# A change to a kernel

A Trainium2 kernel in raw Bass. Each change is traced through the code before it is run; then its result is given, and at the end why.

## The inputs

The reference program's inputs, by name, type and shape:

~~~text
x: float32 [3327, 64]
adj: float32 [3327, 3327]
L0_gnn_W: float32 [128, 64]
L0_gnn_b: float32 [64]
L1_gnn_t: float32 [1]
L1_gnn_B: float32 [64, 64]
L1_gnn_W1: float32 [65, 128]
L1_gnn_b1: float32 [128]
L1_gnn_W2: float32 [128, 64]
L1_gnn_b2: float32 [64]
L2_gnn_weight: float32 [64, 64]
L2_gnn_bias: float32 [64]
L3_gnn_weight: float32 [64, 64]
L3_gnn_bias: float32 [64]
~~~

## The kernel

This version passes the check below. Parts that the changes do not touch are left out, as marked.

~~~python
import concourse.bass as bass
from concourse import mybir
from contextlib import ExitStack
N = 3327
D = 64
HID = 128
P = 128
NB = 26
NP = NB * P
NC = NB // 2
CW = 2 * P
TURNS = 7
KN = 6
NW = D + 1
SPL = 3 * D
EXB = 38
UB = (8, 6)
UO = (0, 8)
UT = (2, 8)
HORIZON = 100
EDGE = 16384.0
MIN_NORM = 1e-15
LN_FLOOR = 2.0 ** -63
TANH_CLIP = 1.0 - 168 * 2.0 ** -24
EPS = 1e-05
L2_EPS = 1e-12
NORM_FLOOR = 2.0 ** -22
def gnn_stack(nc, x, adj_cols, adj_mask, w_self, w_neigh, b0, t1, bt1, w11, b11, w12, b12,
              w_hyp, b_hyp, w_dec, b_dec, out):
    fp32, bf16, i16 = mybir.dt.float32, mybir.dt.bfloat16, mybir.dt.int16
    ALU, ACT = mybir.AluOpType, mybir.ActivationFunctionType
    AX = mybir.AxisListType.X
    ctx = ExitStack()
    with ctx:
        cursor = [(nc.sbuf_base + 63) // 64 * 64]
        def place(name, shape, dt=fp32):
            n = 1
            for s in shape[1:]:
                n *= s
            at = cursor[0]
            cursor[0] = at + (n * mybir.dt.size(dt) + 31) // 32 * 32
            return nc.alloc_sbuf_tensor_at(name, shape, dt, offset=at)
        def sem(name):
            return ctx.enter_context(nc.semaphore(name))
        ident = place("ident", [P, P])
        counts = place("counts", [P, NB, NB], bf16)
        deg = place("deg", [P, NB])
        base = place("base", [P, NB, D])
# ... lines 49 to 84 left out
        zero_row = place("zero_row", [1, 512], bf16)
        ident16 = place("ident16", [P, P], bf16)
        order = place("order", [P, P], bf16)
        row_quad = place("row_quad", [P, 2, 4, D])
# ... lines 89 to 97 left out
        UW = [n * P for n in UB]
# ... lines 99 to 113 left out
        behind3 = cursor[0]
        adj4 = [place("adj4_0", [P, NB * CW], bf16)]
        assert cursor[0] <= nc.sbuf_usable_end, cursor
        cursor[0] = late
        adj4.append(place("adj4_1", [P, NB * CW], bf16))
        w_exp = [place(f"w_exp{k}", [P, NB, CW], i16) for k in range(2)]
        o_buf = place("o_buf", [P, 2, 2, D])
# ... lines 121 to 125 left out
        lo = ctx.enter_context(nc.psum_tensor("lo", [P, 2048], fp32))
        hi = ctx.enter_context(nc.psum_tensor("hi", [P, 2048], fp32))
        agg = lo[:, :].rearrange("p (b n) -> p b n", b=4)
        tp = hi[:, 0:512]
        mm = hi[:, 512:1024]
        ux = hi[:, 1024:1536].rearrange("p (b n) -> p b n", b=2)
        one = hi[:, 1536:2048]
        ux_bank = hi[:, 1024:1536]
        side_ps = [b.rearrange("p (b k n) -> p b k n", b=2, k=2) for b in (tp, mm)]
        dist_ps = hi[:, 0:1024]
        turn_ps = hi[:, 1024:2048].rearrange("p (k n) -> p k n", k=2)
        exp_ps = [hi[:, 0:1024], hi[:, 1024:2048]]
        def acc_at(j):
            return j * 72 + j // 7 * 8
# ... lines 140 to 183 left out
        dist_ready = sem("dist_ready")
        apart = sem("apart")
        prod_ready = sem("prod_ready")
        inv_ready = sem("inv_ready")
# ... lines 188 to 207 left out
        tanh3_ready = sem("tanh3_ready")
        adj4_loaded = [sem(f"adj4_loaded{k}") for k in range(2)]
        exps_made = [sem(f"exps_made{k}") for k in range(2)]
        exps_read = [sem(f"exps_read{k}") for k in range(2)]
# ... lines 212 to 215 left out
            def __init__(self, eng, s):
                self.eng, self.s, self.n, self.base = eng, s, 0, 0
            def __call__(self, ins):
                ins.then_inc(self.s, 1)
                self.n += 1
                self.eng.wait_ge(self.s, self.base + self.n)
            def go(self, ins):
                ins.then_inc(self.s, 1)
                self.n += 1
            def turn(self, start, index, steps):
                self.base, self.n = start + index * steps, 0
        def each_pair(eng, body):
            body(0, 0)
            body(1, 1)
            with eng.Fori(2, NC - 1, 2) as c:
                body(c, 0)
                body(c + 1, 1)
            body(NC - 1, 0)
        UNITS = 4 * NC
        QUADS = [(j, min(4, NB - j)) for j in range(0, NB, 4)]
        NQ = len(QUADS)
        NORMS_AT = NC - NQ
        GROUP = [(j, min(4, NB - j)) for j in range(0, NB, 4)]
        GROUPS = ((len(GROUP) + 1) // 2, len(GROUP) // 2)
        W_SHIFT = 128.0 * HORIZON - EDGE
        def wide(v, n=D):
            return v.unsqueeze(2).broadcast_to([P, v.shape[1], n])
        def pair(t, c):
            return t[:, bass.ds(2 * c, 2)]
# ... lines 245 to 266 left out
            def load_mask(i, r, u, s):
                if not isinstance(s, int) or s >= 1:
                    sp.wait_ge(tr_ready, 2 * (4 * s + 2 * r + u) - 6)
                    sp.wait_ge(dir_ready[u], 2 * s + r - 1)
                at = u * (UW[0] + 6 * P)
                sp.dma_start(mask[u][r][:, :], adj_mask[i, :, at:at + UW[u] + 6 * P]) \
                    .then_inc(mask_loaded[u][r], 16)
# ... lines 274 to 280 left out
            def send(c, q):
                sp.wait_ge(out_made, c + 1)
                sp.dma_start(pair(out, c), o_buf[:, q]).then_inc(out_sent[q], 16)
# ... lines 284 to 287 left out
        def _(pool):
            def load_adj(c, q):
                pool.dma_start(adj[:, c], adj_cols[c]).then_inc(adj_loaded[q], 16)
# ... lines 291 to 300 left out
            def next_adj(c, q):
                pool.wait_ge(adj_loaded[q], (c // 2) * 16)
                load_adj(c, q)
# ... lines 304 to 310 left out
            def residual(c):
                pool.wait_ge(ux_copied, c + 1)
                xb, u, parts, x2 = ux_in[:, :, 0:D], ux_in[:, :, D:2 * D], pair(xb_spl, c), pair(base, c)
                step.go(pool.tensor_copy(parts[:, :, 0:D], xb))
                step(pool.tensor_tensor(x2, xb, wide(deg[:, bass.ds(2 * c, 2)]), ALU.mult))
                step.go(pool.tensor_tensor(xb, xb, parts[:, :, 0:D], ALU.subtract))
                step(pool.tensor_tensor(x2, x_in[:, c % 3], x2, ALU.subtract))
                step(pool.tensor_copy(parts[:, :, D:2 * D], xb))
                step(pool.tensor_tensor(parts[:, :, 2 * D:SPL], xb, parts[:, :, D:2 * D], ALU.subtract))
                pool.tensor_tensor(x2, x2, u, ALU.add).then_inc(base_ready, 1)
            for c in range(NC):
                residual(c)
            pool.wait_ge(agg_ready, NC)
            step(pool.memset(ident16[:, :], 0.0))
            pool.affine_select(out=ident16[:, :], in_=ident16[:, :], compare_op=ALU.not_equal, fill=1.0,
                               base=0, pattern=[[-1, P]], channel_multiplier=1).then_inc(late_made, 1)
            step(pool.memset(order[:, :], 0.0))
# ... lines 328 to 336 left out
            def split_rows(c):
                pool.wait_ge(h2_ready, c + 1)
                v, rest, got = pair(h2, c), rows[:, :, 0:D], pair(parts, c)
                part = [got[:, :, k * D:(k + 1) * D] for k in range(TURNS)]
                step(pool.tensor_copy(part[5], v))
                step(pool.tensor_tensor(rest, v, part[5], ALU.subtract))
                step(pool.tensor_copy(part[6], rest))
                pool.tensor_tensor(part[4], rest, part[6], ALU.subtract).then_inc(parts_ready, 1)
                pool.wait_ge(parts_ready, c + 1)
# ... lines 346 to 351 left out
            def norm(t, k):
                if not isinstance(t, int) or t >= 2:
                    pool.wait_ge(atanh_ready, t - 1)
                pool.wait_ge(inv_ready, t + 1)
                pool.tensor_tensor(nrm[k % 2][:, :], dist[k % 2][:, :], gain[k][:, :], ALU.mult).then_inc(nrm_ready, 1)
            def twice_atanh(t, k):
                u = k % 2
                pool.wait_ge(logs_ready, t + 1)
                pool.tensor_tensor(atanh[u][:, :], atanh[u][:, :], nrm[u][:, :], ALU.subtract) \
                    .then_inc(atanh_ready, 1)
            def masked(s, r):
                t = 4 * s + 2 * r
                pool.wait_ge(gain_ready, t + 1)
                pool.wait_ge(mask_loaded[0][r], 16 * s + 16)
                if not isinstance(t, int) or t >= 2:
                    pool.wait_ge(dir_used, t - 1)
                pool.tensor_tensor(p_dir[0][:, :], gain[2 * r][:, :], mask[0][r][:, 0:UW[0]], ALU.mult) \
                    .then_inc(dir_ready[0], 1)
            def units(s):
                for k in range(4):
                    t = 4 * s + k
                    if not isinstance(t, int) or t >= 1:
                        norm(t - 1, (k - 1) % 4)
                    if not isinstance(t, int) or t >= 2:
                        twice_atanh(t - 2, (k - 2) % 4)
                    if k == 1 and (not isinstance(s, int) or s >= 1):
                        masked(s - 1, 1)
                    elif k == 3:
                        masked(s, 0)
            def load_adj4(c, q):
                pool.dma_start(adj4[q][:, :], adj_cols[c]).then_inc(adj4_loaded[q], 16)
            load_adj4(0, 0)
            units(0)
            with pool.Fori(1, NC) as s:
                units(s)
            norm(UNITS - 1, 3)
            twice_atanh(UNITS - 2, 2)
            masked(NC - 1, 1)
            twice_atanh(UNITS - 1, 3)
            pool.wait_ge(tr_used, UNITS)
            load_adj4(1, 1)
            step(pool.memset(later[:, :, :], 0.0))
# ... lines 394 to 399 left out
            def next_adj4(c, q):
                pool.wait_ge(exps_made[0], GROUPS[0] * (c - 1))
                pool.wait_ge(exps_made[1], GROUPS[1] * (c - 1))
                load_adj4(c, q)
# ... lines 404 to 408 left out
        def _(act):
            step = Chain(act, act_step)
            def root(n, dst, src):
                act.wait_ge(var_ready, n + 1)
                act.activation(dst, src, ACT.Sqrt).then_inc(root_ready, 1)
            def deviation(n, dst, src):
                act.wait_ge(var_ready, n + 1)
                act.activation(dst, src, ACT.Sqrt, scale=1.0 / D, bias=EPS).then_inc(root_ready, 1)
# ... lines 417 to 419 left out
            def copy_hT(c):
                act.wait_ge(turned, NQ + c + 1)
                act.activation(hT[0:D, :], tp[0:D, 0:CW], ACT.Copy).then_inc(hT_ready, 1)
            for i, (j, n) in enumerate(QUADS):
                act.wait_ge(turned, i + 1)
                if i >= 2:
                    act.wait_ge(z_ready, i - 1)
                act.activation(hT4[0:D, i % 2, 0:n * P], (tp, ux_bank)[i % 2][0:D, 0:n * P], ACT.Copy) \
                    .then_inc(hT_ready, 1)
            for k in range(NC + 1):
# ... lines 430 to 444 left out
            AHEAD = NC - 4
            def copy_parts(c):
                act.wait_ge(parts_ready, c + 1)
                got = pair(parts, c)
                for to, part in ((2, 5), (0, 6)):
                    ins = act.activation(got[:, :, to * D:(to + 2) * D].rearrange("p b (k d) -> p b k d", k=2),
                                         got[:, :, part * D:(part + 1) * D].unsqueeze(2)
                                         .broadcast_to([P, 2, 2, D]), ACT.Copy)
                ins.then_inc(parts_copied, 1)
# ... lines 454 to 457 left out
            def copy_own(c):
                act.wait_ge(parts_turned, c + 1)
                act.activation(pair(own, c).rearrange("p b k n -> p b (k n)"),
                               agg[:, c % 2 * 2:c % 2 * 2 + 2, 0:3 * P], ACT.Copy, scale=-2.0).then_inc(own_copied, 1)
            def copy_far_n(k):
                j, n = QUADS[k]
                act.wait_ge(norms_turned, k + 1)
                act.activation(far_n[:, j * P:(j + n) * P], ux_bank[0:KN, 0:n * P], ACT.Copy) \
                    .then_inc(far_n_copied, 1)
# ... lines 467 to 479 left out
            def inverse(t, k):
                act.wait_ge(prod_ready, t + 1)
                step(act.activation(gain[k][:, :], gain[k][:, :], ACT.Ln, bias=LN_FLOOR))
                act.activation(gain[k][:, :], gain[k][:, :], ACT.Exp, scale=-0.5).then_inc(inv_ready, 1)
            def logs(t, k):
                u = k % 2
                act.wait_ge(nrm_ready, t + 1)
                step(act.activation(nrm[u][:, :], nrm[u][:, :], ACT.Relu, scale=-1.0, bias=TANH_CLIP))
                if not isinstance(t, int) or t >= 2:
                    act.wait_ge(gain_ready, t - 1)
                act.activation(atanh[u][:, :], nrm[u][:, :], ACT.Ln, scale=-1.0, bias=1.0 + TANH_CLIP)
                act.activation(nrm[u][:, :], nrm[u][:, :], ACT.Ln, bias=1.0 - TANH_CLIP).then_inc(logs_ready, 1)
            def units(s):
                for r in range(2):
                    for u in range(2):
                        k = 2 * r + u
                        t = 4 * s + k
                        step.turn(act3, t, 2)
                        if isinstance(t, int) and t == 0:
                            step.n = 1
                        inverse(t, k)
                        if not isinstance(t, int) or t >= 1:
                            logs(t - 1, (k - 1) % 4)
            act3 = step.n - 1
            units(0)
            with act.Fori(1, NC) as s:
                units(s)
            step.turn(act3, UNITS, 2)
            step.n = 0
            logs(UNITS - 1, 3)
            def copy_feat(i):
                w = QUADS[i % NQ][1] * P
                act.wait_ge(quad_turned, i + 1)
                if i >= 2:
                    act.wait_ge(lin_ready, i - 1)
                act.activation(featT[:, i % 2, 0:w], (tp, ux_bank)[i % 2][0:D, 0:w], ACT.Copy) \
                    .then_inc(feat_ready, 1)
            for k, (j, n) in enumerate(QUADS):
                act.wait_ge(counts_turned, k + 1)
                act.activation(countsT[:, j * P:(j + n) * P], agg[0:NB, k % 2, 0:n * P], ACT.Copy) \
                    .then_inc(counts_copied, 1)
            for i in range(NQ):
                copy_feat(i)
            root(3 * NC + 1, pn[:, 6, :], pn[:, 5, :])
            act.wait_ge(nv_ready, 1)
            act.activation(pn[:, 7, :], pn[:, 6, :], ACT.Tanh).then_inc(tanh3_ready, 1)
            def group_weights(c, q, g):
                (j, n), k = GROUP[g], g % 2
                act.wait_ge(exps_made[k], GROUPS[k] * c + g // 2 + 1)
                if g == 0 and (not isinstance(c, int) or c >= 2):
                    act.wait_ge(agg_ready, 2 * NC + c - 1)
                act.activation(w_exp[q][:, j:j + n, :].rearrange("p j n -> p (j n)"),
                               exp_ps[k][:, 0:n * CW], ACT.Relu, bias=W_SHIFT).then_inc(exps_read[k], 1)
            for g in range(len(GROUP)):
                group_weights(0, 0, g)
            deviation(3 * NC + 2, pn[:, 2, :], pn[:, 3, :])
            for i in range(NQ, 2 * NQ):
                copy_feat(i)
            def weights(c, q):
                for g in range(0, len(GROUP), 2):
                    group_weights(c, q, g)
            weights(1, 1)
            with act.Fori(2, NC - 1, 2) as c:
                weights(c, 0)
                weights(c + 1, 1)
            weights(NC - 1, 0)
        @block.tensor
        def _(pe):
            pe.wait_ge(weights_loaded, 160)
            pe.wait_ge(consts_made, 2)
            pe.wait_ge(rows_made, 5)
            pe.matmul(one[:, 0:1], t_rows, t_one[:, :], start=True, stop=True).then_inc(bias_ps_ready, 1)
            def turn_pair(c):
                pe.wait_ge(h_ready, NQ + c + 1)
                pe.wait_ge(hT_ready, NQ + c)
                for b in range(2):
                    ins = pe.matmul(tp[0:D, b * P:(b + 1) * P], t_c[:, b, :], ident[:, :], start=True, stop=True)
                ins.then_inc(turned, 1)
            def turn_first(i):
                pe.wait_ge(h_ready, i + 1)
                if i >= 2:
                    pe.wait_ge(hT_ready, i - 1)
                for m in range(QUADS[i][1]):
                    ins = pe.transpose((tp, ux_bank)[i % 2][0:D, m * P:(m + 1) * P], h_quad[:, i % 2, m, :],
                                       ident[:, :])
                ins.then_inc(turned, 1)
            pe.wait_ge(bias_ready, 1)
            turn_first(0)
            for i in range(NQ):
                if i + 1 < NQ:
                    turn_first(i + 1)
                pe.wait_ge(hT_ready, i + 1)
                if i >= 2:
                    pe.wait_ge(z_split, i - 1)
                for m in range(QUADS[i][1]):
                    ins = pe.matmul((mm, one)[i % 2][:, m * P:(m + 1) * P], hT4[:, i % 2, m * P:(m + 1) * P],
                                    w0[:, :], start=True, stop=True)
                ins.then_inc(z_ready, 1)
            def gather(c, b, n, terms, width, first=0, last=NB):
                if b == 0 and first == 0 and n >= 2:
                    pe.wait_ge(agg_read, n - 1)
                for j in range(first, last):
                    ins = pe.matmul(agg[:, n % 2 * 2 + b, 0:width],
                                    adj[:, c, j * CW + b * P:j * CW + (b + 1) * P],
                                    terms[:, j, 0:width], start=(j == 0), stop=(j == NB - 1))
                if b == 1 and last == NB:
                    ins.then_inc(agg_ready, 1)
            EARLY = NC - 3
            pe.wait_ge(z_split, NQ)
            for k in range(NC + 2):
                c = k - 2
                if c >= 0:
                    turn_pair(c)
                if k < NC:
                    pe.wait_ge(adj_loaded[k % 2], (k // 2 + 1) * 16)
                    gather(k, 0, k, z_spl, SPL + NB)
                else:
                    pe.wait_ge(base_ready, EARLY)
                    gather(k - NC, 0, k, xb_spl, SPL, 0, 2 * EARLY)
                if c >= 0:
                    pe.wait_ge(hT_ready, NQ + c + 1)
                    if c >= 1:
                        pe.wait_ge(ux_copied, c)
                        pe.wait_ge(tanh_ready, c)
                    pe.matmul(mm[:, 0:CW], w1h[:, :], hT[0:D, :], start=True, stop=True).then_inc(hid_ready, 1)
                    for b in range(2):
                        pe.matmul(ux[:, b, 0:2 * D], hT[:, b * P:(b + 1) * P], w1u[:, :], start=b == 0, stop=False,
                                  skip_group_check=True)
                if k < NC:
                    gather(k, 1, k, z_spl, SPL + NB)
                else:
                    gather(k - NC, 1, k, xb_spl, SPL, 0, 2 * EARLY)
                if c >= 0:
                    pe.wait_ge(tanh_ready, c + 1)
                    for b in range(2):
                        ins = pe.matmul(ux[:, b, D:2 * D], hidT[:, b * P:(b + 1) * P], w1o[:, :],
                                        start=False, stop=b == 1, skip_group_check=True)
                    ins.then_inc(ux_ready, 1)
            pe.wait_ge(base_ready, NC)
            for c in range(NC):
                for b in range(2):
                    gather(c, b, NC + c, xb_spl, SPL, 2 * EARLY if c < 2 else 0)
            pe.wait_ge(late_made, 3)
            pe.wait_ge(agg_read, 2 * NC)
            def distances(s, r, u):
                t = 4 * s + 2 * r + u
                if t >= 1:
                    pe.wait_ge(apart, t)
                i = 2 * s + r
                for k, (w, v) in enumerate(((own[:, i, 0, :], far12), (own[:, i, 1, :], far12),
                                            (own[:, i, 2, :], far31), (own_n[:, i * P:(i + 1) * P], far_n))):
                    for at in range(0, UW[u], 512):
                        n = min(512, UW[u] - at)
                        col = s * CW + UO[u] * P + at
                        ins = pe.matmul(dist_ps[:, at:at + n], w, v[:, col:col + n], start=k == 0, stop=k == 3)
                ins.then_inc(dist_ready, 1)
            def turn_norms(k):
                j, n = QUADS[k]
                pe.wait_ge(norms_ready, 1)
                if k >= 1:
                    pe.wait_ge(far_n_copied, k)
                    pe.wait_ge(own_n_copied, k)
                for first, bank in ((0, ux_bank), (3, one)):
                    for m in range(n):
                        ins = pe.matmul(bank[0:KN, m * P:(m + 1) * P], norms[:, j + m, first:first + KN],
                                        ident16[:, :], start=True, stop=True)
                ins.then_inc(norms_turned, 1)
            for c in range(NC):
                pe.wait_ge(parts_ready, c + 1)
                pe.wait_ge(parts_copied, c + 1)
                if c >= 2:
                    pe.wait_ge(own_copied, c - 1)
                    pe.wait_ge(far_copied, c - 1)
                for b in range(2):
                    i = 2 * c + b
                    for k, first in enumerate((0, 2, 3)):
                        pe.matmul(agg[:, c % 2 * 2 + b, k * P:(k + 1) * P],
                                  parts[:, i, first * D:first * D + P], ident16[:, :], start=True, stop=True)
                    for k, first in enumerate((5, 4)):
                        ins = pe.matmul(side_ps[c % 2][:, b, k, :], parts[:, i, first * D:first * D + P],
                                        ident16[:, :], start=True, stop=True)
                ins.then_inc(parts_turned, 1)
                if c >= NORMS_AT:
                    turn_norms(c - NORMS_AT)
            pe.wait_ge(own_copied, NC)
            pe.wait_ge(far_copied, NC)
            pe.wait_ge(far_n_copied, NQ)
            pe.wait_ge(own_n_copied, NQ)
            distances(0, 0, 0)
            for k, (j, n) in enumerate(QUADS):
                pe.wait_ge(far_n_copied, k + 1)
                if k >= 4:
                    pe.wait_ge(row_copied[k % 2], (k - 4) // 2 + 1)
                pe.matmul(agg[:, k % 4, 0:n * P], pick_b[:, :], far_n[:, j * P:(j + n) * P],
                          start=True, stop=True).then_inc(row_ready, 1)
            pe.wait_ge(row_copied[0], (NQ + 1) // 2)
            pe.wait_ge(row_copied[1], NQ // 2)
            for b in range(4):
                pe.matmul(agg[:, b, :], zero_row[:, 0:P], zero_row[:, :], start=True, stop=False,
                          skip_group_check=True)
            def turn_gains(s, r, u):
                t = 4 * s + 2 * r + u
                pe.wait_ge(gain_ready, t + 1)
                for h in range(2):
                    if t >= 1:
                        pe.wait_ge(tr_ready, 2 * t - 1 + h)
                    for k in range(3):
                        at = (UT[u] - UO[u] + 3 * h + k) * P
                        ins = pe.transpose(turn_ps[:, h, k * P:(k + 1) * P], gain[2 * r + u][:, at:at + P],
                                           ident[:, :])
                    ins.then_inc(turn_ready, 1)
            def sums(s, r, u):
                pe.wait_ge(dir_ready[u], 2 * s + r + 1)
                for k in range(UB[u]):
                    at = acc_at((2 * s + UO[u] + k) % NB)
                    ins = pe.matmul(lo[:, at:at + NW], p_dir[u][:, k * P:(k + 1) * P],
                                    xrow[:, 2 * s + r, :], start=False, stop=False, skip_group_check=True)
                ins.then_inc(dir_used, 1)
            def sums_turned(s, r, u):
                at = acc_at(2 * s + r)
                for h in range(2):
                    pe.wait_ge(tr_ready, 2 * (4 * s + 2 * r + u) + 1 + h)
                    for k in range(3):
                        m = 3 * h + k
                        ins = pe.matmul(lo[:, at:at + NW], p_tr[u][:, m * P:(m + 1) * P],
                                        xrow[:, 2 * s + UT[u] + m, :], start=False, stop=False,
                                        skip_group_check=True)
                ins.then_inc(tr_used, 1)
            order_of = [(s, r, u) for s in range(NC) for r in range(2) for u in range(2)]
            for t in range(UNITS + 4):
                if t == 3:
                    pe.wait_ge(wrapped, 5)
                if t + 1 < UNITS:
                    distances(*order_of[t + 1])
                if t >= 4:
                    sums(*order_of[t - 4])
                    sums_turned(*order_of[t - 4])
                if 3 <= t < UNITS + 3:
                    turn_gains(*order_of[t - 3])
            pe.wait_ge(late_loaded, 64)
            pe.wait_ge(sums_read, 1)
            for k, (j, n) in enumerate(QUADS):
                if k >= 2:
                    pe.wait_ge(counts_copied, k - 1)
                for m in range(n):
                    ins = pe.matmul(agg[0:NB, k % 2, m * P:(m + 1) * P], counts[:, j + m, :],
                                    ident16[:, :], start=True, stop=True)
                ins.then_inc(counts_turned, 1)
            def turn_quad(i):
                pe.wait_ge(quad_ready, i + 1)
                if i >= 2:
                    pe.wait_ge(feat_ready, i - 1)
                for m in range(QUADS[i % NQ][1]):
                    ins = pe.transpose((tp, ux_bank)[i % 2][0:D, m * P:(m + 1) * P], row_quad[:, i % 2, m, :],
                                       ident[:, :])
                ins.then_inc(quad_turned, 1)
            def linear(i, w):
                pe.wait_ge(feat_ready, i + 1)
                if i >= 2:
                    pe.wait_ge(lin_read, i - 1)
                for m in range(QUADS[i % NQ][1]):
                    ins = pe.matmul((mm, one)[i % 2][:, m * D:(m + 1) * D], featT[:, i % 2, m * P:(m + 1) * P],
                                    w[:, :], start=True, stop=True)
                ins.then_inc(lin_ready, 1)
            def exponents(c, g):
                (j, n), k = GROUP[g], g % 2
                if g >= 2 or c >= 1:
                    pe.wait_ge(exps_read[k], GROUPS[k] * c + g // 2)
                for m in range(n):
                    dst = exp_ps[k][:, m * CW:(m + 1) * CW]
                    pe.matmul(dst, order[:, :], adj4[c % 2][:, (j + m) * CW:(j + m + 1) * CW],
                              start=True, stop=False)
                    ins = pe.matmul(dst, later[:, j + m, :], countsT[:, c * CW:(c + 1) * CW],
                                    start=False, stop=True)
                ins.then_inc(exps_made[k], 1)
            for first, w in ((0, w2h), (NQ, w3d)):
                turn_quad(first)
                for i in range(first, first + NQ):
                    if i + 1 < first + NQ:
                        turn_quad(i + 1)
                    linear(i, w)
                if first == 0:
                    pe.wait_ge(lin_read, NQ)
                    pe.wait_ge(counts_copied, NQ)
                    pe.wait_ge(late_made, 4)
                    pe.wait_ge(adj4_loaded[0], 16)
                    for g in range(len(GROUP)):
                        exponents(0, g)
                    for k in range(2):
                        pe.wait_ge(exps_read[k], GROUPS[k])
            pe.wait_ge(lin_read, 2 * NQ)
            def decayed(c, g):
                todo = [(b, j) for b in range(2) for j in range(NB)]
                first, last = (len(todo) * x // len(GROUP) for x in (g, g + 1))
                if g == 0:
                    for k in range(2):
                        pe.wait_ge(exps_read[k], GROUPS[k] * (c + 1))
                    if c >= 2:
                        pe.wait_ge(agg_read, 2 * NC + c - 1)
                for b, j in todo[first:last]:
                    ins = pe.matmul(agg[:, c % 2 * 2 + b, 0:SPL],
                                    w_exp[c % 2][:, j, b * P:(b + 1) * P].bitcast(bf16),
                                    s_spl[:, j, :], start=(j == 0), stop=(j == NB - 1))
                if g == len(GROUP) - 1:
                    ins.then_inc(agg_ready, 1)
            for c in range(1, NC + 1):
                if c < NC:
                    pe.wait_ge(adj4_loaded[c % 2], (c // 2 + 1) * 16)
                for g in range(len(GROUP)):
                    if c < NC:
                        exponents(c, g)
                    decayed(c - 1, g)
        @block.vector
        def _(dve):
            step = Chain(dve, dve_step)
            s = [small[:, k, :] for k in range(16)]
            def root(n):
                dve.wait_ge(root_ready, n + 1)
            dve.memset(hT[D:NW, :], 1.0).then_inc(rows_made, 1)
            dve.memset(hT4[D:NW, :, :], 1.0).then_inc(rows_made, 1)
            dve.memset(w0[D:NW, D:2 * D], 0.0).then_inc(rows_made, 1)
            dve.memset(w1u[0:D, D:2 * D], 0.0).then_inc(rows_made, 1)
            dve.memset(w1u[D:NW, 0:D], 0.0).then_inc(rows_made, 1)
            dve.wait_ge(x_all_loaded, 16)
            sa = [st_all[:, k, :] for k in range(4)]
            step(dve.tensor_reduce(sa[0], x_all[:, :, :], AX, ALU.add))
            step(dve.scalar_tensor_tensor(x_all[:, :, :], wide(sa[0]), -1.0 / D, x_all[:, :, :], ALU.mult, ALU.add))
            step(dve.tensor_tensor(sq_all[:, :, :], x_all[:, :, :], x_all[:, :, :], ALU.mult))
            dve.tensor_reduce(sa[1], sq_all[:, :, :], AX, ALU.add).then_inc(var_ready, 1)
            root(0)
            step(dve.reciprocal(sa[3], sa[2]))
            def norm0(i):
                j, n = QUADS[i]
                if i >= 2:
                    dve.wait_ge(turned, i - 1)
                dve.scalar_tensor_tensor(h_quad[:, i % 2, 0:n], x_all[:, j:j + n], 0.0, wide(sa[3][:, j:j + n]),
                                         ALU.max, ALU.mult).then_inc(h_ready, 1)
            def split(chain, dst, v, rest, last):
                chain(dve.tensor_copy(dst[:, :, 0:D], v))
                chain(dve.tensor_tensor(rest, v, dst[:, :, 0:D], ALU.subtract))
                chain(dve.tensor_copy(dst[:, :, D:2 * D], rest))
                dve.tensor_tensor(dst[:, :, 2 * D:SPL], rest, dst[:, :, D:2 * D], ALU.subtract).then_inc(last, 1)
            norm0(0)
            norm0(1)
            for i, (j, n) in enumerate(QUADS):
                if i + 2 < NQ:
                    norm0(i + 2)
                dve.wait_ge(z_ready, i + 1)
                m = (mm, one)[i % 2][:, 0:n * P].rearrange("p (b n) -> p b n", b=n)
                step.go(dve.tensor_copy(base[:, j:j + n], m[:, :, 0:D]))
                split(step, z_spl[:, j:j + n, 0:SPL], m[:, :, D:2 * D], r_quad[:, 0:n], z_split)
            def layer_norm(v, h, n, event):
                step(dve.tensor_reduce(s[7], v, AX, ALU.add))
                step(dve.scalar_tensor_tensor(t_b[:, :, :], wide(s[7]), -1.0 / D, v, ALU.mult, ALU.add))
                step(dve.tensor_tensor(t_c[:, :, :], t_b[:, :, :], t_b[:, :, :], ALU.mult))
                dve.tensor_reduce(s[8], t_c[:, :, :], AX, ALU.add).then_inc(var_ready, 1)
                root(n)
                step(dve.reciprocal(s[10], s[9]))
                dve.scalar_tensor_tensor(h, t_b[:, :, :], 0.0, wide(s[10]), ALU.max, ALU.mult) \
                    .then_inc(event, 1)
            def sum_parts(v):
                return v.rearrange("p b (k d) -> p b d k", k=3)
            def layer12(c, q):
                step.turn(start1, c, STEPS1)
                dve.wait_ge(agg_ready, c + 1)
                got = agg[:, 2 * q:2 * q + 2, :]
                step.go(dve.tensor_tensor(rows[:, :, :], got[:, :, 0:SPL], pair(z_spl, c)[:, :, 0:SPL], ALU.add))
                step.go(dve.tensor_copy(pair(counts, c), got[:, :, SPL:SPL + NB]))
                dve.tensor_reduce(deg[:, bass.ds(2 * c, 2)], got[:, :, SPL:SPL + NB], AX, ALU.add) \
                    .then_inc(agg_read, 1)
                dve.wait_ge(agg_read, c + 1)
                step.go(dve.tensor_scalar(s[1], deg[:, bass.ds(2 * c, 2)], 1.0, 1.0, ALU.add, ALU.max))
                step(dve.tensor_reduce(t_a[:, :, :], sum_parts(rows[:, :, :]), AX, ALU.add))
                step(dve.reciprocal(s[2], s[1]))
                step(dve.tensor_tensor(t_a[:, :, :], t_a[:, :, :], wide(s[2]), ALU.mult))
                step(dve.tensor_tensor(t_a[:, :, :], t_a[:, :, :], pair(base, c), ALU.add))
                step(dve.scalar_tensor_tensor(t_b[:, :, :], t_a[:, :, :], 0.0, t_a[:, :, :], ALU.max, ALU.mult))
                dve.tensor_reduce(s[3], t_b[:, :, :], AX, ALU.add).then_inc(var_ready, 1)
                root(2 * c + 1)
                step(dve.tensor_scalar(s[5], s[4], L2_EPS, None, ALU.max))
                step(dve.reciprocal(s[6], s[5]))
                step(dve.scalar_tensor_tensor(t_b[:, :, :], t_a[:, :, :], 0.0, wide(s[6]), ALU.max, ALU.mult))
                dve.wait_ge(x_in_sem[c % 3], (c // 3 + 1) * 16)
                step(dve.tensor_tensor(x_in[:, c % 3], t_b[:, :, :], x_in[:, c % 3], ALU.add))
                if not isinstance(c, int) or c >= 1:
                    dve.wait_ge(turned, NQ + c)
                layer_norm(x_in[:, c % 3], t_c[:, :, :], 2 * c + 2, h_ready)
                assert step.n == STEPS1, step.n
            start1 = step.n
            for c in range(NC):
                layer12(c, c % 2)
            def layer2(c, q):
                step.turn(start2, c, STEPS2)
                dve.wait_ge(agg_ready, NC + c + 1)
                dve.tensor_reduce(t_a[:, :, :], sum_parts(agg[:, 2 * q:2 * q + 2, 0:SPL]), AX, ALU.add) \
                    .then_inc(agg_read, 1)
                dve.wait_ge(agg_read, NC + c + 1)
                step(dve.tensor_tensor(t_a[:, :, :], t_a[:, :, :], pair(base, c), ALU.add))
                dve.tensor_scalar(pair(base, c), t_a[:, :, :], 0.0, None, ALU.add).then_inc(x2_ready, 1)
                layer_norm(t_a[:, :, :], pair(h2, c), 2 * NC + 1 + c, h2_ready)
                dve.wait_ge(h2_ready, c + 1)
                step(dve.tensor_tensor(t_b[:, :, :], pair(h2, c), pair(h2, c), ALU.mult))
                step(dve.tensor_reduce(x2[:, 2 * c:2 * c + 2], t_b[:, :, :], AX, ALU.add))
                assert step.n == STEPS2, step.n
            start2 = start1 + STEPS1 * NC
            for c in range(NC):
                layer2(c, 1 - c % 2)
            start3 = start2 + STEPS2 * NC
            step.turn(start3, 0, 0)
            dve.wait_ge(h2_ready, NC)
            step(dve.memset(zero_row[:, :], 0.0))
            step(dve.memset(norms[:, :, 3:6], 1.0))
            n2 = x2[:, :].unsqueeze(2)
            rest, rest3 = pn[:, 0, :], pn[:, 0, :].unsqueeze(2)
            step(dve.tensor_copy(norms[:, :, 0:1], n2))
            step.go(dve.tensor_copy(norms[:, :, 6:7], n2))
            step(dve.tensor_tensor(rest3, n2, norms[:, :, 0:1], ALU.subtract))
            step.go(dve.tensor_copy(norms[:, :, 1:2], rest3))
            step(dve.tensor_copy(norms[:, :, 7:8], rest3))
            step(dve.tensor_tensor(norms[:, :, 2:3], rest3, norms[:, :, 1:2], ALU.subtract))
            dve.tensor_copy(norms[:, :, 8:9], norms[:, :, 2:3]).then_inc(norms_ready, 1)
            step(dve.tensor_scalar(x_b[:, :], x2[:, :], -1.0, 1.0, ALU.mult, ALU.add))
            for c in range(NC):
                dve.wait_ge(parts_turned, c + 1)
                got = side_ps[c % 2]
                for k, far in ((0, far12), (1, far31)):
                    ins = dve.tensor_copy(far[:, c * CW:(c + 1) * CW].rearrange("p (b n) -> p b n", b=2),
                                          got[:, :, k, :])
                    step.go(ins) if k == 0 else ins.then_inc(far_copied, 1)
                if c >= NORMS_AT:
                    j, n = QUADS[c - NORMS_AT]
                    dve.wait_ge(norms_turned, c - NORMS_AT + 1)
                    dve.tensor_copy(own_n[:, j * P:(j + n) * P], one[0:KN, 0:n * P]).then_inc(own_n_copied, 1)
            for k in range(1, NQ, 2):
                j, n = QUADS[k]
                dve.wait_ge(row_ready, k + 1)
                dve.tensor_copy(x_b_row[:, j * P:(j + n) * P], agg[:, k % 4, 0:n * P]).then_inc(row_copied[1], 1)
            dve.wait_ge(far_copied, NC)
            for far in (far12, far31):
                dve.tensor_copy(far[:, NP:EXB * P], far[:, 0:EXB * P - NP]).then_inc(wrapped, 1)
            dve.wait_ge(xrow_ready, 2)
            step.go(dve.tensor_scalar(xrow[:, 0:NB, D:NW], n2, 1.0, None, ALU.add))
            dve.tensor_scalar(xrow[:, NB:EXB, D:NW], x2[:, 0:EXB - NB].unsqueeze(2), 1.0, None, ALU.add) \
                .then_inc(wrapped, 1)
            dve.wait_ge(far_n_copied, NQ)
            dve.tensor_copy(far_n[:, NP:EXB * P], far_n[:, 0:EXB * P - NP]).then_inc(wrapped, 1)
            dve.wait_ge(row_copied[0], (NQ + 1) // 2)
            dve.wait_ge(row_copied[1], NQ // 2)
            dve.tensor_copy(x_b_row[:, NP:EXB * P], x_b_row[:, 0:EXB * P - NP]).then_inc(wrapped, 1)
            dve.wait_ge(wrapped, 5)
            start3 += step.n
            step.turn(start3, 0, 0)
            def front(s, r, u):
                t = 4 * s + 2 * r + u
                if not isinstance(t, int) or t >= 1:
                    dve.wait_ge(prod_ready, t)
                dve.wait_ge(dist_ready, t + 1)
                d, w = den[:, 0:UW[u]], dist_ps[:, 0:UW[u]]
                step(dve.scalar_tensor_tensor(d, x_b_row[:, bass.ds(s * CW + UO[u] * P, UW[u])],
                                              x_b[:, bass.ds(2 * s + r, 1)], w, ALU.mult, ALU.add))
                if not isinstance(t, int) or t >= 2:
                    dve.wait_ge(nrm_ready, t - 1)
                dve.scalar_tensor_tensor(dist[u][:, :], d, NORM_FLOOR, w, ALU.mult, ALU.max) \
                    .then_inc(apart, 1)
            def product(s, r, u):
                t = 4 * s + 2 * r + u
                dve.wait_ge(apart, t + 1)
                if not isinstance(t, int) or t >= 4:
                    dve.wait_ge(tr_ready, 2 * t - 6)
                    dve.wait_ge(dir_ready[u], 2 * s + r - 1)
                dve.scalar_tensor_tensor(gain[2 * r + u][:, :], den[:, 0:UW[u]], MIN_NORM, dist[u][:, :],
                                         ALU.max, ALU.mult).then_inc(prod_ready, 1)
            def back(s, r, u):
                t = 4 * s + 2 * r + u
                dve.wait_ge(atanh_ready, t + 1)
                dve.scalar_tensor_tensor(gain[2 * r + u][:, :], atanh[u][:, :], 0.5, gain[2 * r + u][:, :],
                                         ALU.mult, ALU.mult).then_inc(gain_ready, 1)
                dve.wait_ge(gain_ready, t + 1)
                dve.wait_ge(mask_loaded[u][r], 16 * s + 16)
                if u == 1:
                    if not isinstance(t, int) or t >= 2:
                        dve.wait_ge(dir_used, t - 1)
                    dve.tensor_tensor(p_dir[u][:, :], gain[2 * r + u][:, :], mask[u][r][:, 0:UW[u]], ALU.mult) \
                        .then_inc(dir_ready[u], 1)
            def back_turned(s, r, u):
                t = 4 * s + 2 * r + u
                if not isinstance(t, int) or t >= 2:
                    dve.wait_ge(tr_used, t - 1)
                for h in range(2):
                    dve.wait_ge(turn_ready, 2 * t + h + 1)
                    dve.tensor_tensor(p_tr[u][:, 3 * h * P:3 * (h + 1) * P], turn_ps[:, h, 0:3 * P],
                                      mask[u][r][:, UW[u] + 3 * h * P:UW[u] + 3 * (h + 1) * P], ALU.mult) \
                        .then_inc(tr_ready, 1)
            def units(s):
                for k in range(4):
                    step.turn(start3, 4 * s + k, 1)
                    front(s, k // 2, k % 2)
                    if not isinstance(s, int) or s >= 1:
                        back_turned(s - 1, k // 2, k % 2)
                    product(s, k // 2, k % 2)
                    if k == 3:
                        back(s, 0, 0)
                    elif not isinstance(s, int) or s >= 1:
                        back(s - 1, (k + 1) // 2, (k + 1) % 2)
# ... lines 984 to 986 left out
            with dve.Fori(2, NC) as s:
                units(s)
            start3 += UNITS
            step.turn(start3, 0, 0)
            back_turned(NC - 1, 0, 0)
# ... lines 992 to 998 left out
            step(dve.tensor_tensor(p[3], p[3], p[4], ALU.mult))
            dve.wait_ge(tr_used, UNITS)
            u_sum, tmp, lin = post[0], post[1], post[2]
            for b in range(4):
# ... lines 1003 to 1011 left out
            def rows_out(i, v, scale, op0):
                j, n = QUADS[i % NQ]
                if i >= 2:
                    dve.wait_ge(quad_turned, i - 1)
                dve.scalar_tensor_tensor(row_quad[:, i % 2, 0:n], v[:, j:j + n], 0.0 if op0 == ALU.max else 1.0,
                                         wide(scale[:, j:j + n]), op0, ALU.mult).then_inc(quad_ready, 1)
            def product(i):
                dve.wait_ge(lin_ready, i + 1)
                n = QUADS[i % NQ][1]
                return (mm, one)[i % 2][:, 0:n * D].rearrange("p (b n) -> p b n", b=n)
            def take(i):
                j, n = QUADS[i]
                dve.tensor_tensor(lin[:, j:j + n], product(i), b2_all[:, :].unsqueeze(1).broadcast_to([P, n, D]),
                                  ALU.add).then_inc(lin_read, 1)
                dve.wait_ge(lin_read, i + 1)
                step(dve.tensor_tensor(tmp[:, j:j + n], lin[:, j:j + n], lin[:, j:j + n], ALU.mult))
                ins = dve.tensor_reduce(p[5][:, j:j + n], tmp[:, j:j + n], AX, ALU.add)
                step.go(ins) if i < NQ - 1 else ins.then_inc(var_ready, 1)
            def ahead(first, out_of, into):
                out_of(first)
                out_of(first + 1)
                for i in range(first, first + NQ):
                    if i + 2 < first + NQ:
                        out_of(i + 2)
                    into(i)
            dve.wait_ge(late_loaded, 64)
            def agg_out(i):
                j, n = QUADS[i]
                step(dve.tensor_tensor(t_quad[:, 0:n], h2[:, j:j + n], wide(p[2][:, j:j + n]), ALU.mult))
                step(dve.tensor_tensor(u_sum[:, j:j + n], u_sum[:, j:j + n], t_quad[:, 0:n], ALU.subtract))
                rows_out(i, u_sum, p[3], ALU.mult)
# ... lines 1043 to 1059 left out
            def split4(i):
                j, n = QUADS[i % NQ]
                split(step, s_spl[:, j:j + n], product(i), t_quad[:, 0:n], lin_read)
            ahead(NQ, lambda i: rows_out(i, hc, p[3], ALU.max), split4)
            start4 = start3 + step.n
            def layer4(c, q):
                for g, (j, n) in enumerate(GROUP):
                    if g % 2 == 1:
                        dve.wait_ge(exps_made[1], GROUPS[1] * c + g // 2 + 1)
                        if g == 1 and (not isinstance(c, int) or c >= 2):
                            dve.wait_ge(agg_ready, 2 * NC + c - 1)
                        dve.tensor_scalar(w_exp[q][:, j:j + n, :].rearrange("p j n -> p (j n)"),
                                          exp_ps[1][:, 0:n * CW], W_SHIFT, 0.0, ALU.add, ALU.max) \
                            .then_inc(exps_read[1], 1)
            def result(c, q):
                step.turn(start4, c, 1)
                dve.wait_ge(agg_ready, 2 * NC + c + 1)
                dve.tensor_reduce(t_a[:, :, :], sum_parts(agg[:, 2 * q:2 * q + 2, 0:SPL]), AX, ALU.add) \
                    .then_inc(agg_read, 1)
                dve.wait_ge(agg_read, 2 * NC + c + 1)
                if not isinstance(c, int) or c >= 2:
                    dve.wait_ge(out_sent[q], c // 2 * 16)
                step(dve.tensor_scalar(t_a[:, :, :], t_a[:, :, :], 2.0 ** (127 - HORIZON), None, ALU.mult))
                dve.tensor_tensor(o_buf[:, q], t_a[:, :, :], pair(base, c), ALU.add).then_inc(out_made, 1)
                dve.wait_ge(out_made, c + 1)
            def both(c, q):
                layer4(c, q)
                if not isinstance(c, int) or c >= 2:
                    result(c - 2, q)
# ... lines 1089 to 1099 left out
def kernel(x, adj, L0_gnn_W, L0_gnn_b, L1_gnn_t, L1_gnn_B, L1_gnn_W1, L1_gnn_b1, L1_gnn_W2, L1_gnn_b2,
# ... lines 1101 to 1133 left out
    for name, a in laid.items():
        arrays[f"in_{name}"] = np.ascontiguousarray(a)
        args.append(nc.dram_tensor(f"in_{name}", a.shape, mybir.dt.from_np(a.dtype), kind="ExternalInput").ap())
    args.append(nc.dram_tensor("out_rows", (P, NB, D), mybir.dt.float32, kind="ExternalOutput").ap())
# ... lines 1138 to 1141 left out
~~~

## The check

Each version is built for the chip and then run in the instruction-level simulator with its race detector on. The run must end, and the outputs must be finite and agree with the reference within bounds. A version can fail by a data race, a semaphore race, a deadlock, NaN or inf, wrong values, a read of memory that it has not written, or a refusal by the build. The simulator fills memory that was never written with NaN and refuses most reads of bytes that still belong to an earlier tile. The race detector takes semaphore waits and drains, with what follows from them, as order. Queue order serves between TensorE's matmuls and transposes, except in the row-tile case below; on another engine it does not order a compute instruction's write after an earlier compute instruction's read, whatever the distance. It also counts as data races, when nothing orders them, two engines on one PSUM bank and 32-partition quadrant, reads included; two matmuls from different row tiles of one tiling mode into one bank and quadrant; and two Pool instructions in which different Q7 cores both read or both write the same 16 partitions, the cores being counted from each operand's start partition. A wait on an engine's compute instruction covers its earlier compute instructions. Most reads of SBUF or PSUM bytes last written under another tensor's name are refused, padding included.

## Change 1, to the kernel above

~~~diff
--- before.py
+++ after.py
@@ -705,10 +705,17 @@
                                         xrow[:, 2 * s + UT[u] + m, :], start=False, stop=False,
                                         skip_group_check=True)
                 ins.then_inc(tr_used, 1)
+            def hold_clock(n):
+                for _ in range(n):
+                    pe.matmul(tp[:, :], ident16[:, :], adj4[0][:, 0:512], start=True, stop=True)
             order_of = [(s, r, u) for s in range(NC) for r in range(2) for u in range(2)]
             for t in range(UNITS + 4):
                 if t == 3:
                     pe.wait_ge(wrapped, 5)
+                if t == UNITS:
+                    pe.wait_ge(apart, UNITS)
+                    pe.wait_ge(adj4_loaded[0], 16)
+                    hold_clock(14)
                 if t + 1 < UNITS:
                     distances(*order_of[t + 1])
                 if t >= 4:
@@ -716,6 +723,7 @@
                     sums_turned(*order_of[t - 4])
                 if 3 <= t < UNITS + 3:
                     turn_gains(*order_of[t - 3])
+            hold_clock(16)
             pe.wait_ge(late_loaded, 64)
             pe.wait_ge(sums_read, 1)
             for k, (j, n) in enumerate(QUADS):
@@ -767,6 +775,7 @@
                         exponents(0, g)
                     for k in range(2):
                         pe.wait_ge(exps_read[k], GROUPS[k])
+                    hold_clock(14)
             pe.wait_ge(lin_read, 2 * NQ)
             def decayed(c, g):
                 todo = [(b, j) for b in range(2) for j in range(NB)]
~~~

### Trace

1. Hunks in order.
 - Hunk 1a: `hold_clock(n)` issues n matmuls into `tp` (`hi[:, 0:512]`, one bank) from `ident16` and `adj4[0][:, 0:512]`, with no `then_inc`.
 - Hunk 1b: at `t == UNITS` (52), two waits, `apart >= 52` and `adj4_loaded[0] >= 16`, then 14 matmuls.
 - Hunk 2: 16 matmuls after the unit loop.
 - Hunk 3: 14 matmuls after the `exps_read` waits, in the `first == 0` branch.

2. Operands. `ident16` is bf16 [128,128], and `adj4[0]` is bf16 [128, 26*256 = 6656], so columns 0 to 511 are inside. K = 128, M = 128 and N = 512 fp32 fill exactly 2 KiB, the Trainium skill's one-bank limit for a matmul output. Pool builds `ident16`, and the PE has already passed `pe.wait_ge(late_made, 3)`. `load_adj4(0, 0)` writes all of `adj4[0]` under that name before Pool's `units(0)`, and hunk 1b waits for the full 16. Both operands are written before the first read.

3. Hunk 1b, PSUM: could the DVE still read `tp` as part of `dist_ps`? `distances(*order_of[t + 1])` last runs at t = 50, for unit 51. `front` increments `apart` on its second read of `dist_ps`; the value 52 covers unit 51, and a wait on an engine's compute instruction covers its earlier compute instructions. No distances are issued at t = 51 or later. The bank is free, and `pe.wait_ge(apart, UNITS)` shows it.

4. Can that wait deadlock? Front 51 needs `dist_ready` 52 (issued at t = 50), `prod_ready` 51 and `nrm_ready` 50. Before it in `units(12)` on the DVE come `back_turned` of unit 46, whose gains are turned at PE t = 49, and `back` of unit 47, which needs `dir_used` 46, reached at t = 49 by `sums` of unit 45. `back_turned` of 46 needs `tr_used` 45, from `sums_turned` of unit 44 at t = 48. Every PE part comes before t = 52, so the PE does not wait on its own later work. The DMA of `adj4[0]` is queued early and waits for nothing in this loop.

5. Accumulators. Does `start=True` in `tp` disturb open groups? The long sums are in `lo`, and `first_mm` clears only its own bank. `turn_ps` begins at `hi` column 1024. They are untouched.

6. Hunk 2. No engine reads `tp` between the loop and `copy_feat(0)`, which waits on `quad_turned`. The PE's `turn_quad(0)` write follows the hold matmuls on the same queue; MATMULs complete in program order, and both use K = 128, so no different row tiles are involved. `load_adj4(1, 1)` writes the other buffer. At this point the next load of `adj4[0]` cannot have begun: `next_adj4(2, ...)` would need `exps_made[0] >= 4`, and no exponents exist yet. Clean.

7. Hunk 3, PSUM. `exponents(0, g)` for g = 0 to 6 fills `exp_ps[0]` four times and `exp_ps[1]` three times. `GROUPS = (4, 3)`, and both `exps_read` waits cover the ACT and DVE readers. `copy_feat(6)` on `tp` had ended, since `linear(6)` waited `feat_ready` 7. The next `turn_quad(7)` goes to `ux_bank`. The bank is clean.

8. Hunk 3, SBUF: who may rewrite `adj4[0]` now? Pool's `next_adj4(c, q)` has
`pool.wait_ge(exps_made[0], GROUPS[0] * (c - 1))` and `pool.wait_ge(exps_made[1], GROUPS[1] * (c - 1))`, then `load_adj4(c, q)`.
For c = 2 the thresholds are 4 and 3. These are exactly the counts after `exponents(0, 6)`, before the PE passes its `exps_read` waits and issues the hold matmuls. PE's later `adj4_loaded[c % 2]` with c = 2 needs 32 on semaphore 0, so chunk 2 does go into `adj4[0]`.

9. Does anything order that DMA after the 14 new reads? The hold matmuls increment nothing, and `exps_made` was raised by earlier PE instructions; a wait on those does not cover later ones. The `exps_read` waits only delay the PE. So the DMA write to columns 0 to 511 of `adj4[0]` and the 14 reads are unordered. The calling lines of `next_adj4` are left out, but its printed body shows the waits that guard the load. In the passing code the last reads of chunk 0 were in `exponents(0, g)`, which those thresholds do cover.

10. Remaining: `adj4_loaded[0]` at 16 in hunk 1b cannot be met by a second load, since that load needs `exps_made`. The `tp` results are never consumed, so output values are not directly changed.

11. Weighing: hunks 1 and 2 hold. Hunk 3 reads `adj4[0]` after the semaphore that releases the buffer to the chunk 2 load. The forecast is a data race in SBUF between the PE's hold matmuls and Pool's DMA; nothing earlier is expected to fail.

Verdict before the run: it fails with a data race (chance of passing: 5 in 100).

### Result

The version failed with a data race.

~~~text
RaceCondition: Single-core race (core 0)
READ(adj4_0_120) without proper synchronization with prior op WRITE(adj4_0_120) that updates adj4_loaded0 to 32, but this READ only waited on adj4_loaded0 >= 16. The prior op is SDMA packets on SWDGE queue 0 (qPoolDynamic) engines 0,1,2,3,4,5,6,7,8,9,10,11,12,13,14,15 (#15 on engine 0).
Prior Instruction I-757 :  PL DMACopy out=[dt.bfloat16@adj4_0_120_set:[[6656, 128], [1, 6656]], R64[Pool_bcreg0_lo:Pool_bcreg0_hi]] in=[dt.float32@in_adj_cols_set:R[Pool_tmp_755][[6656, 128], [1, 6656]], R64[Pool_bcreg0_lo:Pool_bcreg0_hi]] queue=qPoolDynamic mode=Copy oob_is_err=True cce_op=AluOpType.bypass single_packet=False ant_dge_precooked=False  update:S[adj4_loaded0]+=16
Current Instruction I-5206 :  PE Matmult wait:S[exps_read1]>=3 out=[dt.float32@hi_set:[[2048, 128], [1, 512]]] in=[dt.bfloat16@adj4_0_120_set:[[6656, 128], [1, 512]], dt.bfloat16@ident16_85_set:[[128, 128], [1, 128]]] start_tensor_calc=True stop_tensor_calc=True tile_size=(128, 128) tile_position=(0, 0) 
~~~

## Trying a fix

Steps 8 and 9 found this. Write I-757, which raises `adj4_loaded0` to 32, is the chunk 2 load; read I-5206, with `exps_read1` >= 3, is hunk 3's first hold matmul, covered only by 16. The repair needs an operand not yet released: `adj4[1]`.

~~~diff
--- before.py
+++ after.py
@@ -706,7 +706,7 @@
                                         skip_group_check=True)
                 ins.then_inc(tr_used, 1)
-            def hold_clock(n):
+            def hold_clock(n, q=0):
                 for _ in range(n):
-                    pe.matmul(tp[:, :], ident16[:, :], adj4[0][:, 0:512], start=True, stop=True)
+                    pe.matmul(tp[:, :], ident16[:, :], adj4[q][:, 0:512], start=True, stop=True)
             order_of = [(s, r, u) for s in range(NC) for r in range(2) for u in range(2)]
             for t in range(UNITS + 4):
@@ -776,5 +776,6 @@
                     for k in range(2):
                         pe.wait_ge(exps_read[k], GROUPS[k])
-                    hold_clock(14)
+                    pe.wait_ge(adj4_loaded[1], 16)
+                    hold_clock(14, 1)
             pe.wait_ge(lin_read, 2 * NQ)
             def decayed(c, g):
~~~

Hunk 3 now reads chunk 1 after its full count of 16. The chunk 3 load needs `exps_made` at 8 and 6, raised only by later `exponents(1, g)`, so it follows these reads. `load_adj4(1, 1)` waits only for `tr_used`, already complete, so no deadlock is expected. The PE waits for the same 16 later anyway. The remaining risk is a hidden conflict on `ident16`, whose placement is partly unprinted. Chance of passing: 92 in 100.

The patched version passed the check.

The pass confirms that chunk 1 in `adj4[1]` is loaded and not yet released at hunk 3; no hunk was tested alone, and the patched version was not run on a chip. The patch cures the fault and keeps all 44 hold matmuls. It gives up one freedom: hunk 3 cannot start before chunk 1 has landed. Hunks 1 and 2 may keep `adj4[0]`, because no `exponents` call has run there. No other printed place needs mending.

## Why change 1 failed

The rule is the check's: semaphore waits, with what follows from them, make the order. A wait on an engine's compute instruction covers that instruction and its earlier compute instructions, not those issued later. In the passing kernel the last reads of chunk 0 were inside `exponents(0, g)`, which the thresholds of `next_adj4` cover.

On a chip the matmul could stream a mixture of chunks 0 and 2. By the code nothing consumes that result: later writes to `tp` start afresh with `start=True` or a transpose. The outputs would not change (not run).

The trace in hindsight. The forecast of the trace was right, and steps 8 and 9 decided it.

Step 7 is false in a detail. It says the waits "cover the ACT and DVE readers", yet `group_weights(0, 0, g)` runs on ACT for all seven g, which already makes up the 4 and 3 increments. The readers for chunk 0 are therefore on ACT alone, as far as the printed counts show; the calls of the DVE's `layer4` are left out. The bank is still free.

Step 9 rested partly on left-out calls of `next_adj4`; the message settles that the load ran without an order against the read. The patched version passed with the same counts of hold matmuls in the same three places, which supports steps 3 to 7 on `tp` being free and on the `apart` wait, in the simulator.

To carry over. When filler matmuls read a double-buffered operand, check which increments release that buffer for its next DMA. Reads issued after those increments need their own order, even if their result is discarded.
